# A change to a kernel

A Trainium2 kernel in raw Bass. Each change is traced through the code before it is run; then its result is given, and at the end why.

## The inputs

From the reference program:

~~~python
kernel_name = 'mk_gnn_ffn_d1_gnn_r8_54cc2d'
~~~

The reference program's inputs, by name, type and shape:

~~~text
x: float32 [12500, 256]
src: int32 [212500]
dst: int32 [212500]
edge_weight: float32 [212500]
L0_gnn_W: float32 [256, 256]
L0_gnn_b: float32 [256]
L0_ffn_gate_w: float32 [256, 8]
L0_ffn_gate_b: float32 [8]
L0_ffn_W1: float32 [8, 256, 512]
L0_ffn_b1: float32 [8, 512]
L0_ffn_W2: float32 [8, 512, 256]
L0_ffn_b2: float32 [8, 256]
~~~

## The kernel

This version passes the check below. Parts that the changes do not touch are left out, as marked.

~~~python
from contextlib import ExitStack
from dataclasses import dataclass, field
import concourse.bass as bass
from concourse import mybir
F32 = mybir.dt.float32
I32 = mybir.dt.int32
ALU = mybir.AluOpType
ACT = mybir.ActivationFunctionType
AX = mybir.AxisListType
P = 128
N, D = 12500, 256
E_EDGES = 212500
NX, H = 8, 512
KD = D // P
KH = H // P
EPS = 1e-5
CG = 8
GROUP = CG * P
NG = -(-E_EDGES // GROUP)
assert NG % 2 == 0
NCH = NG * CG
W = 80
WG = 64
MAX_WINDOWS = NG + N // WG + 1
R = 3
NT = -(-N // P)
LAST = N - (NT - 1) * P
NPAD = NT * P
# ... lines 29 to 33 left out
SIZES = tuple(n for e in EPOCH_SIZES for n in e)
assert sum(SIZES) == NT
PARTS = [(sum(SIZES[:k]), sum(SIZES[:k + 1])) for k in range(len(SIZES))]
PART_OF = [k for k, n in enumerate(SIZES) for _ in range(n)]
NK = len(PARTS)
NE = len(EPOCH_SIZES)
# ... lines 40 to 42 left out
XR = 16
XW = D + 2 * NX
C_CW, C_ID = D, D + NX
S = 16384
BLOCKS = S // P
EPOCH_ITEMS = [(2 * (min(N, b * P) - a * P) + NX * (P - 1)) // P for a, b in zip(EPOCH_TILES, EPOCH_TILES[1:])]
FIRST_ITEM = [sum(EPOCH_ITEMS[:m]) for m in range(NE + 1)]
NI = FIRST_ITEM[-1]
STAGE = 3 * P
STAGES = 3
# ... lines 53 to 58 stand in the diff
LBLOCKS = [(b, min(LB, LJ - b)) for b in range(0, LJ, LB)]
NLB = len(LBLOCKS)
LBUF = 6
# ... lines 62 to 64 left out
def ends_epoch(k):
    return k == NK - 1 or EPOCH_OF[k + 1] != EPOCH_OF[k]
# ... lines 67 to 82 left out
class Turn:
# ... lines 84 to 87 left out
    load_x: int = -1
    linear: int = -1
    gate: int = -1
    softmax: int = -1
    choose: int = -1
    place: int = -1
    refill: int = -1
# ... lines 95 to 101 stand in the diff
    combines: list = field(default_factory=list)
def plan(with_sums):
    turns = []
    seq = [-1, -1, -1]
    lin = gate = tau = 0
    part_done, sent_at = {}, {}
    soft_at, choose_at, place_at = {}, {}, {}
    send_next, item_next, fetch_next, result_at = 0, 0, 0, {}
    lin_at, gate_at, refill_at = {}, {}, {}
    while True:
# ... lines 112 to 116 left out
        busy = with_sums and tau < NG
# ... lines 118 to 129 left out
        if gate < NT and gate in lin_at and lin_at[gate] < tau:
            k = PART_OF[gate]
            if gate != PARTS[k][0] or k == 0 or place_at.get(k - 1, tau) < tau:
                t.gate = gate
                gate_at[gate] = tau
                gate += 1
        for k in range(NK):
            end = PARTS[k][1] - 1
            if k in choose_at and k not in place_at and choose_at[k] < tau:
                t.place = place_at[k] = tau
                t.place = k
# ... lines 141 to 156 stand in the diff
        for _ in range(n_steps):
            entering = -1
            if item_next < open_to:
                entering = item_next
                item_next += 1
            step = (*seq, entering)
            if any(i >= 0 for i in step):
                t.steps.append(step)
# ... lines 165 to 184 stand in the diff
    return sum(t.linear >= 0 for t in PLAN[:g + 2])
for _g in range(NG):
    assert PER_GROUP * _g + BAND + W <= (RING + freed_before(_g)) * P
for _turn in PLAN:
    if _turn.linear >= 0:
        assert group_of_tile(_turn.linear) <= PLAN.index(_turn) - 2
def build(nc, x, src, dst, wgt_in, first, last, gnn_wT_in, gnn_b, gate_w, gate_b, w1_in, b1_in, w2_in, b2, out):
    slots = nc.dram_tensor("slots", (NX * S, XW), F32, kind="Internal").ap()
    sums_d = nc.dram_tensor("sums_d", (P, KD, NPAD + WG), F32, kind="Internal").ap()
    results = nc.dram_tensor("results", (2 * NPAD + 2 * NX * P, D), F32, kind="Internal").ap()
    result_pairs = results[0:2 * NPAD].rearrange("(c n) f -> n c f", c=2)
    x1_d = nc.dram_tensor("x1_d", (N, D), F32, kind="Internal").ap()
    xhat = nc.dram_tensor("xhat", (N, D), F32, kind="Internal").ap()
    stages = [nc.dram_tensor(f"stage{i}", (STAGE, XW), F32, kind="Internal").ap() for i in range(STAGES)]
    blocks = slots.rearrange("(n p) f -> n p f", p=P)
    x_main, xhat_main = (a[0:P * LJ].rearrange("(p j) f -> p j f", p=P) for a in (x, xhat))
    with ExitStack() as s:
        sb = lambda name, shape, dt=F32: s.enter_context(nc.sbuf_tensor(name, shape, dt))
        ring = lambda name, n, shape, dt=F32: [sb(f"{name}{i}", shape, dt) for i in range(n)]
        sem = lambda name: s.enter_context(nc.semaphore(name))
        sems = lambda name, n: [sem(f"{name}{i}") for i in range(n)]
        B_SUM, B_TURN, B_XI, B_H0, B_H1, B_Y, B_NODE, B_GATE = [
            s.enter_context(nc.psum_tensor(f"bank{i}", [P, 512], F32)) for i in range(8)]
        B_H = B_H0, B_H1
        acc = sb("acc", [P, KD, RCOLS + W])
        w1, w2 = sb("w1", [P, W1B, KD, H]), sb("w2", [P, NX, KH, D])
        b1T, b2B = sb("b1T", [P, NX * KH]), sb("b2B", [P, NX, D])
        gnn_wT, gnn_bB = sb("gnn_wT", [P, KD, D]), sb("gnn_bB", [P, D])
        gate_wS, gate_bB = sb("gate_wS", [P, KD, NX]), sb("gate_bB", [P, NX])
# ... lines 214 to 220 stand in the diff
        flags, wide_f, wide = sb("flags", [1, 8]), sb("wide_f", [1, 1]), sb("wide", [1, 1], I32)
        rows = ring("rows", R, [P, CG, D])
        spread = ring("spread", 2, [P, CG, W])
        in_win, sums_n = sb("in_win", [P, CG]), sb("sums_n", [W, D])
        pre_rows = [a[:, 2 * i:2 * i + 2].rearrange("p e k n -> p (e k n)").rearrange("p (j f) -> p j f", f=D) for a in (w1, w2) for i in range(a.shape[1] // 2)]
        assert len(pre_rows) == LBUF
        pre_bn, pre_mv = ring("pre_bn", 2, [P, LB, 6]), ring("pre_mv", 2, [P, LB, 2])
# ... lines 228 to 231 left out
        x_t = ring("x_t", XB, [P, D])
# ... lines 233 to 235 left out
        xs = sb("xs", [P, XR, XW])
        xs_i = xs[:].bitcast(I32)
        xnT = sb("xnT", [P, KD, P])
        prob, prob2, mask1, mask2, cand, both, pos = (sb(n, [P, NTM, NX]) for n in ("prob", "prob2", "mask1", "mask2", "cand", "both", "pos"))
# ... lines 240 to 245 left out
        first_choice, sort_mask = sb("first_choice", [P, 2 * P]), ring("sort_mask", 2, [P, 2 * P])
        sorted_x = ring("sorted_x", 2, [P, 2, XW])
        queue_end = ring("queue_end", 2, [P, NX])
        round_i, end_i, up_i, block_i = sb("round_i", [P, NX], I32), sb("end_i", [1, NX], I32), sb("up_i", [1, NX], I32), sb("block_i", [1, NX], I32)
        block_f = ring("block_f", 2, [1, NX])
        new_n, upto_n, off, off_step = sb("new_n", [1, NX]), ring("upto_n", 2, [1, NX]), sb("off", [1, NX]), sb("off_step", [1, NX])
        item_iota, item_f = sb("item_iota", [1, NI]), sb("item_f", [1, NI])
        item_new, item_t, item_e_f = sb("item_new", [1, NI]), sb("item_t", [1, NI]), sb("item_e_f", [1, NI])
# ... lines 254 to 263 stand in the diff
        win_sums = xiT[0][:, :, 0:WG]
        src_in, src_rest, edges_in, base_in, last_in, wgt_loaded = sem("src_in"), sem("src_rest"), sem("edges_in"), sem("base_in"), sem("last_in"), sem("wgt_loaded")
        node_params, gate_params, w_in, b2_in, b1_in_sem = sem("node_params"), sem("gate_params"), sem("w_in"), sem("b2_in"), sem("b1_in")
        set_zero, set_iota, set_rest, dve_set, flag_set, pre_step = sem("set_zero"), sem("set_iota"), sem("set_rest"), sem("dve_set"), sem("flag_set"), sem("pre_step")
        pre_in, pre_out = sems("pre_in", LBUF), sems("pre_out", LBUF)
        pre_stats, pre_aggr, pre_root, pre_inv, pre_coef, pre_norm = (
            sem("pre_stats"), sem("pre_aggr"), sem("pre_root"), sem("pre_inv"), sem("pre_coef"), sem("pre_norm"))
        raw_stats, raw_aggr, raw_root, raw_inv, raw_coef, mean_out = (
            sem("raw_stats"), sem("raw_aggr"), sem("raw_root"), sem("raw_inv"), sem("raw_coef"), sem("mean_out"))
        rows_in, spread_ready = sems("rows_in", R), sem("spread_ready")
        summed, sums_n_ready, sums_turned, added, zeroed, folded = (
            sem("summed"), sem("sums_n_ready"), sem("sums_turned"), sem("added"), sem("zeroed"), sem("folded"))
        x_in, x_biased, lin_summed, x1_ready, x1_out = sems("x_in", XB), sem("x_biased"), sem("lin_summed"), sem("x1_ready"), sems("x1_out", XB)
        ln_stats, ln_aggr, ln_root, coef_ready, xn_ready = sem("ln_stats"), sem("ln_aggr"), sem("ln_root"), sem("coef_ready"), sem("xn_ready")
        xn_turned, xnT_ready, logits_done = sem("xn_turned"), sem("xnT_ready"), sem("logits_done")
        exp_ready, exp_done, mask_ready, ranked, gate_free, routed, listed, route_step = (
            sem("exp_ready"), sem("exp_done"), sem("mask_ready"), sem("ranked"), sem("gate_free"), sem("routed"), sem("listed"), sem("route_step"))
        blank_out, tails_in = sem("blank_out"), sem("tails_in")
        half_mask, mask_set, sort_done, sorted_ready, staged, runs_in = (
# ... lines 283 to 290 stand in the diff
        block = s.enter_context(nc.Block())
        in_idx = [xs_i[:, q, 0:CG] for q in range(2)]
# ... lines 293 to 296 left out
        def valid_rows(t):
            return LAST if t == NT - 1 else P
# ... lines 299 to 313 left out
        def _(pool):
# ... lines 315 to 319 left out
            def gather(g):
                q = g % R
                for c in range(CG):
                    pool.indirect_dma_start(rows[q][:, c, :], None, x if g < RAW else xhat,
                                            bass.IndirectOffsetOnAxis(ap=src_t[:, g * CG + c:g * CG + c + 1], axis=0)).then_inc(rows_in[q], 16)
# ... lines 325 to 341 left out
                           allow_small_or_imprecise_dtypes=True).then_inc(set_rest, 1)
            gather(1)
# ... lines 344 to 351 stand in the diff
                        if t.gather >= R:
                            pool.wait_ge(summed, t.gather - R + 1)
# ... lines 354 to 356 left out
                    for i in t.results:
                        scatter_result(i)
            def general():
# ... lines 360 to 362 left out
                with pool.Fori(0, NG // 2) as v:
                    for q in range(2):
                        pool.wait_ge(idx_ready, v * 2 + q + 1)
                        pool.sem_inc(rows_begun, 1)
                        for c in range(CG):
                            pool.indirect_dma_start(
                                rows[q][:, c, :], None, xhat,
                                bass.IndirectOffsetOnAxis(ap=in_idx[q][:, c:c + 1], axis=0)).then_inc(rows_in[q], 16)
            either(pool, turns, general)
        @block.sync
        def _(sp):
# ... lines 374 to 388 left out
            sp.dma_start(last_i[:], last).then_inc(last_in, 16)
            sp.dma_start(dst_rel[:].bitcast(I32), dst).then_inc(edges_in, 16)
# ... lines 391 to 399 left out
            def load_x(t):
                n = valid_rows(t)
                if t >= XB:
                    sp.wait_ge(xn_ready, t - XB + 1)
                    sp.wait_ge(x1_out[t % XB], 16 * (t // XB))
                sp.dma_start(x_t[t % XB][0:n, :], x[t * P:t * P + n, :]).then_inc(x_in[t % XB], 16)
            for t in range(XB):
                load_x(t)
            sp.wait_ge(dve_set, 2)
            for e in range(NX):
                sp.dma_start(blocks[(e + 1) * BLOCKS - 1], empty[:]).then_inc(blank_out, 16)
# ... lines 411 to 425 stand in the diff
                sp.wait_ge(routed, k + 1)
                at = loaded_row(sp, run_ends[k % 2][:, j].rearrange("p c e -> p (c e)"))
                sp.wait_ge(staged[t % STAGES], 16 * (t // STAGES + 1))
                if t:
                    sp.wait_ge(runs_in, 16 * NX * t)
                if t in EPOCH_TILES[1:]:
                    sp.wait_ge(tails_in, 16 * NX * EPOCH_OF[k])
                for e in range(NX):
                    a = nc.s_assert_within(at[e], 0, 2 * P, skip_runtime_bounds_check_because="a sum of a tile's counts")
                    b = nc.s_assert_within(at[NX + e], 0, NX * S - 2 * P, skip_runtime_bounds_check_because="S holds every token")
                    sp.dma_start(slots[bass.ds(b, P), :], stages[t % STAGES][bass.ds(a, P), :]).then_inc(runs_in, 16)
            def fill_tails(k):
                sp.wait_ge(runs_in, 16 * NX * PARTS[k][1])
                for e in range(NX):
                    at = sp.value_load(end_i[:, e:e + 1], min_val=0, max_val=NX * S - 2 * P)
                    sp.dma_start(slots[bass.ds(at, P), :], blank[:]).then_inc(tails_in, 16)
            def load_xi(i):
                k = part_of_item(i)
                if i == 0 or part_of_item(i - 1) != k:
                    sp.wait_ge(listed, k + 1)
                    sp.wait_ge(runs_in, 16 * NX * PARTS[k][1])
# ... lines 447 to 454 left out
                if i >= XI:
                    sp.wait_ge(y_ready, i - XI + 1)
                sp.dma_start(xi[i % XI][:], blocks[bass.ds(b, 1)].rearrange("o p f -> p (o f)")).then_inc(xi_in[i % XI], 16)
                if i >= W1B:
# ... lines 459 to 476 stand in the diff
                if t >= 4:
                    sp.wait_ge(lin_summed, t - 3)
# ... lines 479 to 482 left out
            def turns(plan, fast):
                for t in plan:
                    if t.prep >= 0:
# ... lines 486 to 513 stand in the diff
                    store_rows(b)
                clear = acc[:].rearrange("p k n -> p (k n)")
                flat = sums_d.rearrange("p k n -> p (k n)")
                cols, size = KD * (RCOLS + W), KD * (NPAD + WG)
# ... lines 518 to 542 left out
        def _(pe):
            pe.wait_ge(set_rest, 1)
            pe.wait_ge(dve_set, 1)
            def turn_sums(g):
# ... lines 547 to 549 left out
                for k in range(KD):
                    done = nc.tensor.transpose(B_TURN[:, k * W:(k + 1) * W], sums_n[:, k * P:(k + 1) * P], ident[0:W, 0:W])
                done.then_inc(sums_turned, 1)
            def sums(g):
                q = g % R
                pe.wait_ge(rows_in[q], 16 * CG * (g // R + 1))
                pe.wait_ge(spread_ready, g + 1)
                if g:
                    pe.wait_ge(sums_n_ready, g)
                for c in range(CG):
                    done = nc.tensor.matmul(B_SUM[0:W, 0:D], spread[g % 2][:, c, :], rows[q][:, c, :],
                                            start=c == 0, stop=c == CG - 1)
                if g < RAW:
                    for c in range(CG):
                        done = nc.tensor.matmul(B_SUM[0:W, D:D + 1], spread[g % 2][:, c, :], minus8[:, c:c + 1],
                                                start=c == 0, stop=c == CG - 1)
                done.then_inc(summed, 1)
            def linear(t, fast):
                if fast:
                    pe.wait_ge(added, group_of_tile(t) + 1)
                    if t % RING == 0 and t:
                        pe.wait_ge(folded, t // RING)
                else:
                    pe.wait_ge(refilled[t % 4], 16 * (t // 4 + 1))
                if t == 0:
# ... lines 575 to 595 stand in the diff
                if t:
                    pe.wait_ge(xnT_ready, t)
                if k and t == PARTS[k][0]:
                    pe.wait_ge(gate_free, k)
                for b in range(KD):
                    done = nc.tensor.transpose(B_GATE[:, D + b * P:D + (b + 1) * P], xs[:, t % XR, b * P:(b + 1) * P], ident[:])
                done.then_inc(xn_turned, 1)
            def logits(t):
                j = t - PARTS[PART_OF[t]][0]
                pe.wait_ge(xnT_ready, t + 1)
                if t == 0:
                    pe.wait_ge(gate_params, 32)
                for b in range(KD):
                    done = nc.tensor.matmul(B_GATE[:, j * NX:(j + 1) * NX], xnT[:, b, :], gate_wS[:, b, :],
                                            start=b == 0, stop=b == KD - 1)
                done.then_inc(logits_done, 1)
            def rank(k):
                n = SIZES[k] * NX
                pe.wait_ge(mask_ready, k + 1)
                chosen = both[:, 0:SIZES[k], :].rearrange("p t e -> p (t e)")
                nc.tensor.matmul(B_GATE[:, 0:n], below[:], chosen, start=True, stop=True)
                nc.tensor.matmul(B_GATE[:, n:2 * n], ones[:], chosen, start=True, stop=True).then_inc(ranked, 1)
            def turn_xi(i):
                pe.wait_ge(xi_in[i % XI], 16 * (i // XI + 1))
                if i:
                    pe.wait_ge(xiT_ready, i)
                for b in range(KD):
                    done = nc.tensor.transpose(B_XI[:, b * P:(b + 1) * P], xi[i % XI][:, b * P:(b + 1) * P], ident[:])
                done.then_inc(xi_turned, 1)
            def up(i):
                pe.wait_ge(w1_in_sem[i % W1B], 16 * (i // W1B + 1))
                pe.wait_ge(xiT_ready, i + 1)
                if i >= 2:
                    pe.wait_ge(hT_ready, i - 1)
                for j in range(KH):
                    for b in range(KD):
                        done = nc.tensor.matmul(B_H[i % 2][:, j * P:(j + 1) * P], w1[:, i % W1B, b, j * P:(j + 1) * P], xiT[i % 2][:, b, :],
                                                start=b == 0, stop=b == KD - 1)
                done.then_inc(h_summed, 1)
            def down(i):
                if i == 0:
                    pe.wait_ge(w_in, 16 * NX)
                pe.wait_ge(listed, part_of_item(i) + 1)
                e = pe.value_load(item_e[:, i:i + 1], min_val=0, max_val=NX - 1)
                pe.wait_ge(hT_ready, i + 1)
                if i:
                    pe.wait_ge(y_ready, i)
                for j in range(KH):
                    done = nc.tensor.matmul(B_Y[:, 0:D], hT[i % 2][:, j, :], w2[:, bass.ds(e, 1), j, :].rearrange("p o f -> p (o f)"),
                                            start=j == 0, stop=j == KH - 1)
                done.then_inc(y_summed, 1)
            def step_down(a, c):
                if a >= 0:
                    down(a)
# ... lines 650 to 679 stand in the diff
                        step_down(a, c)
            def general():
                with pe.Fori(0, NG // 2) as v:
                    for q in range(2):
                        w0 = pe.value_load(win_start[:, bass.ds(v * 2 + q, 1)], min_val=0, max_val=MAX_WINDOWS)
                        w_end = pe.value_load(win_start[:, bass.ds(v * 2 + q + 1, 1)], min_val=1, max_val=MAX_WINDOWS)
                        with pe.Fori(w0, w_end) as w:
                            pe.wait_ge(rows_in[q], v * (16 * CG) + 2 * 16 * CG)
                            pe.wait_ge(win_spread, w + 1)
                            for k in range(KD):
                                for c in range(CG):
                                    done = nc.tensor.matmul(B_SUM[:, k * WG:(k + 1) * WG], rows[q][:, c, k * P:(k + 1) * P],
                                                            spread[0][:, c, 0:WG], start=c == 0, stop=c == CG - 1)
                            done.then_inc(win_summed, 1)
            either(pe, turns, general)
        @block.scalar
        def _(act):
            def normalise_rows(b):
                q, (_, n) = b % LBUF, LBLOCKS[b]
                act.wait_ge(pre_coef, b + 1)
                for j in range(n):
                    done = nc.scalar.activation(pre_rows[q][:, j, :], pre_rows[q][:, j, :], ACT.Identity,
                                                bias=pre_shift[:, q, j:j + 1], scale=pre_rstd[:, q, j:j + 1])
                if b == NLB - 1:
                    done = nc.scalar.activation(pre_rows[q][0:LREST, n, :], pre_rows[q][0:LREST, n, :], ACT.Identity,
                                                bias=pre_shift[0:LREST, q, n:n + 1], scale=pre_rstd[0:LREST, q, n:n + 1])
                done.then_inc(pre_norm, 1)
# ... lines 707 to 714 left out
            def load_weights():
# ... lines 716 to 719 left out
                act.dma_start(b2B[:].rearrange("p e f -> p (e f)"), b2.rearrange("e f -> (e f)").partition_broadcast(P)).then_inc(b2_in, 16)
                act.dma_start(b1T[:], b1_in).then_inc(b1_in_sem, 16)
            act.wait_ge(dve_set, 1)
            def copy_sums(g):
# ... lines 724 to 726 left out
                if g < RAW:
                    nc.scalar.activation(mean_n[:], B_SUM[0:W, D:D + 1], ACT.Copy).then_inc(mean_out, 1)
                    act.wait_ge(mean_out, g + 1)
                    nc.scalar.activation(sums_n[:], B_SUM[0:W, 0:D], ACT.Identity, bias=mean_n[:]).then_inc(sums_n_ready, 1)
                else:
                    nc.scalar.activation(sums_n[:], B_SUM[0:W, 0:D], ACT.Copy).then_inc(sums_n_ready, 1)
            def normalise(t):
                if t >= XR:
                    act.wait_ge(sort_done, 2 * (t - XR) + 2)
                act.wait_ge(coef_ready, t + 1)
                nc.scalar.activation(xs[:, t % XR, 0:D], x_t[t % XB][:], ACT.Identity,
                                     bias=shift[t % XB][:], scale=rstd[t % XB][:]).then_inc(xn_ready, 1)
            def copy_sorted(t, h):
# ... lines 740 to 746 stand in the diff
                    act.wait_ge(logits_done, t)
                nc.scalar.activation(xnT[:].rearrange("p k n -> p (k n)"), B_GATE[:, D:2 * D], ACT.Copy).then_inc(xnT_ready, 1)
            def exponent(k):
                act.wait_ge(exp_ready, k + 1)
                nc.scalar.activation(prob[:, 0:SIZES[k], :], prob[:, 0:SIZES[k], :], ACT.Exp).then_inc(exp_done, 1)
            def copy_xiT(i):
# ... lines 753 to 755 left out
                nc.scalar.activation(xiT[i % 2][:].rearrange("p k n -> p (k n)"), B_XI[:, 0:D], ACT.Copy).then_inc(xiT_ready, 1)
            def gelu(i):
# ... lines 758 to 760 left out
                e = act.value_load(item_e[:, i:i + 1], min_val=0, max_val=NX - 1)
                act.wait_ge(h_summed, i + 1)
                if i >= 2:
                    act.wait_ge(y_summed, i - 1)
                for j in range(KH):
                    done = nc.scalar.activation(hT[i % 2][:, j, :], B_H[i % 2][:, j * P:(j + 1) * P], ACT.Gelu,
                                                bias=b1T[:, bass.ds(e * KH + j, 1)])
                done.then_inc(hT_ready, 1)
            def turns(plan, fast):
# ... lines 770 to 784 stand in the diff
                        normalise_rows(t.prep)
                    for _, _, c, _ in t.steps[:1]:
# ... lines 787 to 795 stand in the diff
                        if c >= 0:
# ... lines 797 to 802 stand in the diff
                for b in range(NLB):
                    block_root(b)
                    normalise_rows(b)
                load_weights()
                with act.Fori(0, NG // 2) as v:
                    for q in range(2):
                        act.wait_ge(win_group, v * 2 + q + 1)
                        nc.scalar.activation(in_idx[q], src_t[:, bass.ds((v * 2 + q) * CG, CG)], ACT.Copy).then_inc(idx_ready, 1)
            either(act, turns, general)
        @block.vector
        def _(dve):
            nc.vector.memset(eps[:], EPS)
            nc.vector.memset(acc[:], 0.0)
# ... lines 816 to 823 stand in the diff
                nc.vector.memset(keep_et[n][:], 1.0)
            nc.vector.memset(blank[:], 0.0).then_inc(dve_set, 1)
# ... lines 826 to 860 left out
            nc.vector.tensor_scalar(empty[:, C_ID:], blank[:, C_ID:], float(NX * P), None, op0=ALU.add).then_inc(dve_set, 1)
# ... lines 862 to 867 left out
            def moments(b):
# ... lines 869 to 871 left out
                for m, j in some:
                    done = nc.vector.bn_stats(pre_bn[b % 2][0:m, j, :], pre_rows[q][0:m, j, :])
                done.then_inc(pre_stats, 1)
# ... lines 875 to 877 left out
                for m, j in some:
                    done = nc.vector.bn_aggr(pre_mv[b % 2][0:m, j, :], pre_bn[b % 2][0:m, j, :])
                done.then_inc(pre_aggr, 1)
# ... lines 881 to 889 left out
            def raw_moments(g):
                q = g % R
                dve.wait_ge(rows_in[q], 16 * CG * (g // R + 1))
                for c in range(CG):
                    done = nc.vector.bn_stats(bn8[:, c, :], rows[q][:, c, :])
                done.then_inc(raw_stats, 1)
                dve.wait_ge(raw_stats, g + 1)
                for c in range(CG):
                    done = nc.vector.bn_aggr(mv8[:, c, :], bn8[:, c, :])
                done.then_inc(raw_aggr, 1)
# ... lines 900 to 908 left out
            def spread_group(g):
                if g >= 2:
                    dve.wait_ge(summed, g - 1)
                for c in range(CG):
                    done = nc.vector.tensor_scalar(spread[g % 2][:, c, :], iota_w[:], dst_rel[:, g * CG + c:g * CG + c + 1],
                                                   w8[:, c:c + 1] if g < RAW else wgt[:, g * CG + c:g * CG + c + 1],
                                                   op0=ALU.is_equal, op1=ALU.mult)
                done.then_inc(spread_ready, 1)
# ... lines 917 to 926 left out
            def fold(m, n_added):
                dve.wait_ge(added, n_added)
                nc.vector.tensor_tensor(acc[:, :, 0:W], acc[:, :, 0:W], acc[:, :, RCOLS:], op=ALU.add).then_inc(folded, 1)
# ... lines 930 to 958 left out
            steps = [0]
# ... lines 960 to 967 left out
            def softmax(k):
# ... lines 969 to 975 left out
            def choose(k):
# ... lines 977 to 1001 left out
            def place(k):
# ... lines 1003 to 1006 left out
                end_old, end = queue_end[k % 2], queue_end[1 - k % 2]
# ... lines 1008 to 1015 left out
                if k >= 2:
                    dve.wait_ge(runs_in, 16 * NX * PARTS[k - 2][1])
                    dve.wait_ge(half_mask, PARTS[k - 2][1])
                    dve.wait_ge(mask_set, PARTS[k - 2][1])
# ... lines 1020 to 1025 left out
                nc.vector.tensor_tensor(flat_ps, offs, B_GATE[:, 0:n * NX], op=ALU.add).then_inc(gate_free, 1)
# ... lines 1027 to 1042 left out
            def mask_choices(t):
                k = PART_OF[t]
                j = t - PARTS[k][0]
                at = [place_f[k % 2][:, c, j:j + 1] for c in range(2)]
                if t:
                    dve.wait_ge(mask_set, t)
                if t >= 2:
                    dve.wait_ge(sort_done, 2 * (t - 2) + 2)
                nc.vector.tensor_scalar(first_choice[:], iota_s[:], at[0], None, op0=ALU.is_equal).then_inc(half_mask, 1)
                dve.wait_ge(half_mask, t + 1)
                nc.vector.scalar_tensor_tensor(sort_mask[t % 2][:], iota_s[:], at[1], first_choice[:],
                                               op0=ALU.is_equal, op1=ALU.add).then_inc(mask_set, 1)
# ... lines 1055 to 1090 left out
                                        op0=ALU.arith_shift_right).then_inc(listed, 1)
            def result(i):
                if i == 0:
# ... lines 1094 to 1115 stand in the diff
                for t in plan:
                    if 0 <= t.sums < RAW:
# ... lines 1118 to 1123 stand in the diff
                        fold(t.linear // RING, group_of_tile(t.linear) + 1)
                    if 0 <= t.sums < RAW:
                        raw_coefficients(t.sums)
                    if t.sums >= 0:
                        spread_group(t.sums)
# ... lines 1129 to 1135 left out
                    if t.linear >= 0:
                        node(t.linear, fast)
                        n_clear += fast
                    for u in t.combines:
                        combine(u)
                    if t.softmax >= 0:
                        softmax(t.softmax)
                    if t.choose >= 0:
# ... lines 1144 to 1151 stand in the diff
            def general():
                for b in range(NLB):
                    moments(b)
# ... lines 1155 to 1157 left out
                with dve.Fori(0, NG // 2) as v:
                    for q in range(2):
# ... lines 1160 to 1165 left out
                        with dve.Fori(w0, w_end) as w:
                            dve.wait_ge(win_ready, w + g + 2)
                            for c in range(CG):
                                done = nc.vector.tensor_scalar(spread[0][:, c, 0:WG], iota_w[:, 0:WG], in_win[:, c:c + 1],
                                                               wgt[:, bass.ds(g * CG + c, 1)], op0=ALU.is_equal, op1=ALU.mult)
                            done.then_inc(win_spread, 1)
# ... lines 1172 to 1180 left out
def layout(inputs):
# ... lines 1182 to 1185 left out
    w1, w2 = np.asarray(inputs["L0_ffn_W1"]), np.asarray(inputs["L0_ffn_W2"])
# ... lines 1187 to 1217 left out
~~~

## The check

Each version is built for the chip and then run in the instruction-level simulator with its race detector on. The run must end, and the outputs must be finite and agree with the reference within bounds. A version can fail by a data race, a semaphore race, a deadlock, NaN or inf, wrong values, a read of memory that it has not written, or a refusal by the build. The simulator fills memory that was never written with NaN and refuses most reads of bytes that still belong to an earlier tile.

## Change 1, to the kernel above

~~~diff
--- before.py
+++ after.py
@@ -53,6 +53,8 @@
 XI = 6
 XB = 3
 W1B = 4
+YB = 4
+CB = 6
 LB = 8
 LJ = N // P
 LREST = N - LJ * P
@@ -95,7 +97,7 @@
     mask: int = -1
     sort: int = -1
     stage: int = -1
-    runs: int = -1
+    stores: list = field(default_factory=list)
     steps: list = field(default_factory=list)
     results: list = field(default_factory=list)
     fetches: list = field(default_factory=list)
@@ -141,16 +143,16 @@
             elif k in soft_at and k not in choose_at and soft_at[k] < tau:
                 choose_at[k] = tau
                 t.choose = k
-            elif k not in soft_at and gate_at.get(end, tau) < tau:
+            elif k not in soft_at and gate_at.get(end, tau + 1) <= tau:
                 soft_at[k] = tau
                 t.softmax = k
-        if turns:
-            t.sort, t.stage, t.runs = turns[-1].mask, turns[-1].sort, turns[-1].stage
-        if send_next < NT and place_at.get(PART_OF[send_next], tau + 1) <= tau:
-            t.mask = send_next
+        if send_next < NT and place_at.get(PART_OF[send_next], tau) < tau:
+            t.mask = t.sort = send_next
             send_next += 1
-        if t.runs >= 0 and t.runs == PARTS[PART_OF[t.runs]][1] - 1:
-            sent_at[PART_OF[t.runs]] = tau
+        if turns and turns[-1].sort >= 0:
+            t.stage = turns[-1].sort
+            if t.stage == PARTS[PART_OF[t.stage]][1] - 1:
+                sent_at[PART_OF[t.stage]] = tau
         open_to = max([sure_items(k) for k in sent_at if sent_at[k] < tau], default=0)
         waiting = open_to - item_next
         n_steps = (1 + (waiting > 6 and tau % 2 == 0)) if busy else 1 if NK - 1 not in sent_at else 3
@@ -165,20 +167,21 @@
             seq = [*seq[1:], entering]
         if turns and 0 <= turns[-1].linear < NT - XB:
             t.load_x = turns[-1].linear + XB
+        for back in turns if not busy else turns[:-1]:
+            t.results += [s[0] for s in back.steps if s[0] >= 0 and s[0] not in result_at]
         if turns:
-            t.results = [s[0] for s in turns[-1].steps if s[0] >= 0]
-            t.combines = turns[-1].fetches
+            t.combines, t.stores = turns[-1].fetches, turns[-1].combines
         for i in t.results:
             result_at[i] = tau
         for _ in range(1 if busy else 2):
             if fetch_next < NT:
                 m = EPOCH_OF[PART_OF[fetch_next]]
-                if result_at.get(FIRST_ITEM[m + 1] - 1, tau) < tau - (1 if busy else 0):
+                if result_at.get(FIRST_ITEM[m + 1] - 1, tau) < tau - (2 if busy else 0):
                     t.fetches.append(fetch_next)
                     fetch_next += 1
         turns.append(t)
         tau += 1
-        if t.combines and t.combines[-1] == NT - 1:
+        if t.stores and t.stores[-1] == NT - 1:
             return turns
 PLAN, PLAN_GENERAL = plan(True), plan(False)
 def freed_before(g):
@@ -214,7 +217,7 @@
         ident, below, ones = sb("ident", [P, P]), sb("below", [P, P]), sb("ones", [P, P])
         iota_w, part_iota, valid, beyond = sb("iota_w", [P, W]), sb("part_iota", [P, 1]), sb("valid", [P, 1]), sb("beyond", [P, 1])
         rev, id_base, id_t = sb("rev", [P, NX]), sb("id_base", [P, NTM]), sb("id_t", [P, NTM])
-        result_i = ring("result_i", 2, [P, 1], I32)
+        result_i = ring("result_i", YB, [P, 1], I32)
         src_t, dst_rel, wgt = sb("src_t", [P, NCH], I32), sb("dst_rel", [P, NCH]), sb("wgt", [P, NCH])
         base_i, base_m, last_i, base_f = sb("base_i", [1, NG], I32), sb("base_m", [1, NG], I32), sb("last_i", [1, NG], I32), sb("base_f", [1, NG])
         win_start = sb("win_start", [1, NG + 1], I32)
@@ -254,10 +257,10 @@
         item_be = sb("item_be", [1, NI, 2], I32)
         item_b, item_e = item_be[:, :, 0], item_be[:, :, 1]
         blank = sb("blank", [P, XW])
-        got, res = ring("got", 2, [P, 2, D]), ring("res", 2, [P, D])
+        got, res = ring("got", CB, [P, 2, D]), ring("res", CB, [P, D])
         xi = ring("xi", XI, [P, XW])
         empty = xi[0]
-        xiT, hT, y_sb = ring("xiT", 2, [P, KD, P]), ring("hT", 2, [P, KH, P]), ring("y_sb", 2, [P, D])
+        xiT, hT, y_sb = ring("xiT", 2, [P, KD, P]), ring("hT", 2, [P, KH, P]), ring("y_sb", YB, [P, D])
         hT_flat = [a[:].rearrange("p k n -> p (k n)") for a in hT]
         base_b, iota_g = hT_flat[0][:, 0:NG].bitcast(I32), hT_flat[0][0:1, NG:2 * NG]
         wins_i, wins_f = hT_flat[1][0:1, 0:NG].bitcast(I32), hT_flat[1][0:1, NG:2 * NG]
@@ -283,8 +286,8 @@
             sem("half_mask"), sem("mask_set"), sem("sort_done"), sem("sorted_ready"), sems("staged", STAGES), sem("runs_in"))
         xi_in, w1_in_sem, xi_turned, xiT_ready, h_summed, hT_ready, y_summed, y_biased, y_ready, y_out, result_i_ready = (
             sems("xi_in", XI), sems("w1_in", W1B), sem("xi_turned"), sem("xiT_ready"), sem("h_summed"), sem("hT_ready"),
-            sem("y_summed"), sem("y_biased"), sem("y_ready"), sems("y_out", 2), sem("result_i_ready"))
-        got_in, res_in, half_added, res_ready, res_out = sems("got_in", 2), sems("res_in", 2), sem("half_added"), sem("res_ready"), sems("res_out", 2)
+            sem("y_summed"), sem("y_biased"), sem("y_ready"), sems("y_out", YB), sem("result_i_ready"))
+        got_in, res_in, half_added, res_ready, res_out = sems("got_in", CB), sems("res_in", CB), sem("half_added"), sem("res_ready"), sems("res_out", CB)
         idx_ready, rows_begun, win_ready, win_spread, win_summed, win_loaded, win_added, win_stored, win_group, cleared = (
             sem("idx_ready"), sem("rows_begun"), sem("win_ready"), sem("win_spread"), sem("win_summed"), sem("win_loaded"), sem("win_added"), sem("win_stored"), sem("win_group"), sem("cleared"))
         refilled = sems("refilled", 4)
@@ -344,8 +347,8 @@
             pool.wait_ge(src_rest, 16)
             def scatter_result(i):
                 pool.wait_ge(y_ready, i + 1)
-                pool.indirect_dma_start(results, bass.IndirectOffsetOnAxis(ap=result_i[i % 2][:], axis=0),
-                                        y_sb[i % 2][:], None).then_inc(y_out[i % 2], 16)
+                pool.indirect_dma_start(results, bass.IndirectOffsetOnAxis(ap=result_i[i % YB][:], axis=0),
+                                        y_sb[i % YB][:], None).then_inc(y_out[i % YB], 16)
             def turns(plan, fast):
                 for t in plan:
                     if t.gather >= 2:
@@ -411,15 +414,6 @@
             for a in stages:
                 sp.dma_start(a[2 * P:], blank[:]).then_inc(blank_out, 16)
             sp.wait_ge(blank_out, 16 * (NX + STAGES))
-            def store_x1(t):
-                n = valid_rows(t)
-                sp.wait_ge(x1_ready, t + 1)
-                sp.dma_start(x1_d[t * P:t * P + n, :], x_t[t % XB][0:n, :]).then_inc(x1_out[t % XB], 16)
-            def store_sorted(t):
-                if t >= STAGES:
-                    sp.wait_ge(runs_in, 16 * NX * (t - STAGES + 1))
-                sp.wait_ge(sorted_ready, 2 * t + 2)
-                sp.dma_start(stages[t % STAGES][0:2 * P].rearrange("(h p) f -> p h f", p=P), sorted_x[t % 2][:]).then_inc(staged[t % STAGES], 16)
             def copy_runs(t):
                 k = PART_OF[t]
                 j = t - PARTS[k][0]
@@ -459,18 +453,18 @@
                     sp.wait_ge(h_summed, i - W1B + 1)
                 sp.dma_start(w1[:, i % W1B], w1_in[:, bass.ds(e, 1)].rearrange("p o k h -> p (o k) h")).then_inc(w1_in_sem[i % W1B], 16)
             def load_results(t, first):
-                n, b = valid_rows(t), t % 2
+                n, b = valid_rows(t), t % CB
                 if first:
                     last = FIRST_ITEM[EPOCH_OF[PART_OF[t]] + 1]
-                    for q in range(2):
-                        sp.wait_ge(y_out[q], 16 * len(range(q, last, 2)))
+                    for q in range(YB):
+                        sp.wait_ge(y_out[q], 16 * len(range(q, last, YB)))
                 sp.wait_ge(x1_out[t % XB], 16 * (t // XB + 1))
-                if t >= 2:
-                    sp.wait_ge(res_out[b], 16 * (t // 2))
+                if t >= CB:
+                    sp.wait_ge(res_out[b], 16 * (t // CB))
                 sp.dma_start(res[b][0:n, :], x1_d[t * P:t * P + n, :]).then_inc(res_in[b], 16)
                 sp.dma_start(got[b][0:n], result_pairs[t * P:t * P + n]).then_inc(got_in[b], 16)
             def store_out(t):
-                n, b = valid_rows(t), t % 2
+                n, b = valid_rows(t), t % CB
                 sp.wait_ge(res_ready, t + 1)
                 sp.dma_start(out[t * P:t * P + n, :], res[b][0:n, :]).then_inc(res_out[b], 16)
             def refill(t):
@@ -486,28 +480,24 @@
                         load_ahead(t.prep + 4)
                     if t.refill >= 0:
                         refill(t.refill)
-                    if t.stage >= 0:
-                        store_sorted(t.stage)
-                    if t.runs >= 0:
-                        copy_runs(t.runs)
-                        k = PART_OF[t.runs]
-                        if t.runs == PARTS[k][1] - 1 and ends_epoch(k):
-                            fill_tails(k)
-                    if t.load_x >= 0:
-                        load_x(t.load_x)
+                    for u in t.stores:
+                        store_out(u)
                     for step in t.steps:
                         if step[3] >= 0:
                             load_xi(step[3])
-                    for u in t.combines:
-                        store_out(u)
                     for u in t.fetches:
                         load_results(u, u in EPOCH_TILES)
-                    if t.linear >= 0:
-                        store_x1(t.linear)
+                    if t.load_x >= 0:
+                        load_x(t.load_x)
                     if t.prep >= 0:
                         store_rows(t.prep)
-                for b in range(2):
-                    sp.wait_ge(res_out[b], 16 * (NT // 2))
+                    if t.stage >= 0:
+                        copy_runs(t.stage)
+                        k = PART_OF[t.stage]
+                        if t.stage == PARTS[k][1] - 1 and ends_epoch(k):
+                            fill_tails(k)
+                for b in range(CB):
+                    sp.wait_ge(res_out[b], 16 * len(range(b, NT, CB)))
             def general():
                 for b in range(NLB):
                     load_ahead(b + 4)
@@ -575,21 +565,16 @@
                     pe.wait_ge(node_params, 32)
                 else:
                     pe.wait_ge(x1_ready, t)
-                if n_sorted[0]:
-                    pe.wait_ge(sorted_ready, 2 * n_sorted[0])
-                n_linear[0] = t + 1
                 for k in range(KD):
                     done = nc.tensor.matmul(B_NODE[:, 0:D], tile(t)[:, k, :], gnn_wT[:, k, :], start=k == 0, stop=k == KD - 1)
                 done.then_inc(lin_summed, 1)
             def sort(t, h):
                 if h == 0:
                     pe.wait_ge(mask_set, t + 1)
-                pe.wait_ge(x1_ready, n_linear[0])
                 if t or h:
                     pe.wait_ge(sorted_ready, 2 * t + h)
-                nc.tensor.matmul(B_NODE[:, 0:XW], sort_mask[t % 2][:, h * P:(h + 1) * P], xs[:, t % XR, :],
+                nc.tensor.matmul(B_TURN[:, KD * W:KD * W + XW], sort_mask[t % 2][:, h * P:(h + 1) * P], xs[:, t % XR, :],
                                  start=True, stop=True).then_inc(sort_done, 1)
-            n_linear, n_sorted = [0], [0]
             def turn_node(t):
                 k = PART_OF[t]
                 pe.wait_ge(xn_ready, t + 1)
@@ -650,30 +635,28 @@
                 if c >= 0:
                     turn_xi(c)
             def turns(plan, fast):
-                n_linear[0] = n_sorted[0] = 0
                 for t in plan:
                     for _, b, _, _ in t.steps[:1]:
                         if b >= 0:
                             up(b)
                     if t.add >= 0:
                         turn_sums(t.add)
+                    if t.gate >= 0:
+                        turn_node(t.gate)
+                    if t.linear >= 0:
+                        linear(t.linear, fast)
+                    for a, _, c, _ in t.steps[:1]:
+                        step_down(a, c)
+                    if t.gate >= 0:
+                        logits(t.gate)
+                    if t.place >= 0:
+                        rank(t.place)
                     if t.sort >= 0:
                         sort(t.sort, 0)
-                    if t.gate >= 0:
-                        turn_node(t.gate)
-                    for a, _, c, _ in t.steps[:1]:
-                        step_down(a, c)
+                    if t.sums >= 0:
+                        sums(t.sums)
                     if t.sort >= 0:
                         sort(t.sort, 1)
-                        n_sorted[0] = t.sort + 1
-                    if t.linear >= 0:
-                        linear(t.linear, fast)
-                    if t.gate >= 0:
-                        logits(t.gate)
-                    if t.choose >= 0:
-                        rank(t.choose)
-                    if t.sums >= 0:
-                        sums(t.sums)
                     for a, b, c, _ in t.steps[1:]:
                         if b >= 0:
                             up(b)
@@ -740,7 +723,16 @@
                 act.wait_ge(sort_done, 2 * t + h + 1)
                 if t >= 2 and h == 0:
                     act.wait_ge(staged[(t - 2) % STAGES], 16 * ((t - 2) // STAGES + 1))
-                nc.scalar.activation(sorted_x[t % 2][:, h, :], B_NODE[:, 0:XW], ACT.Copy).then_inc(sorted_ready, 1)
+                nc.scalar.activation(sorted_x[t % 2][:, h, :], B_TURN[:, KD * W:KD * W + XW], ACT.Copy).then_inc(sorted_ready, 1)
+            def store_sorted(t):
+                if t >= STAGES:
+                    act.wait_ge(runs_in, 16 * NX * (t - STAGES + 1))
+                act.wait_ge(sorted_ready, 2 * t + 2)
+                act.dma_start(stages[t % STAGES][0:2 * P].rearrange("(h p) f -> p h f", p=P), sorted_x[t % 2][:]).then_inc(staged[t % STAGES], 16)
+            def store_x1(t):
+                n = valid_rows(t)
+                act.wait_ge(x1_ready, t + 1)
+                act.dma_start(x1_d[t * P:t * P + n, :], x_t[t % XB][0:n, :]).then_inc(x1_out[t % XB], 16)
             def copy_xnT(t):
                 act.wait_ge(xn_turned, t + 1)
                 if t:
@@ -770,15 +762,18 @@
                 for t in plan:
                     if t.add >= 0:
                         copy_sums(t.add)
+                    if t.stage >= 0:
+                        copy_sorted(t.stage, 1)
+                        store_sorted(t.stage)
                     if 0 <= t.sums < RAW:
                         raw_group_root(t.sums)
                     if t.prep >= 0:
                         block_root(t.prep)
+                    if t.choose >= 0:
+                        exponent(t.choose)
                     for _, b, _, _ in t.steps[:1]:
                         if b >= 0:
                             gelu(b)
-                    if t.sort >= 0:
-                        copy_sorted(t.sort, 0)
                     if t.gate >= 0:
                         copy_xnT(t.gate)
                     if t.prep >= 0:
@@ -787,9 +782,7 @@
                         if c >= 0:
                             copy_xiT(c)
                     if t.sort >= 0:
-                        copy_sorted(t.sort, 1)
-                    if t.softmax >= 0:
-                        exponent(t.softmax)
+                        copy_sorted(t.sort, 0)
                     for _, b, c, _ in t.steps[1:]:
                         if b >= 0:
                             gelu(b)
@@ -797,6 +790,7 @@
                             copy_xiT(c)
                     if t.linear >= 0:
                         normalise(t.linear)
+                        store_x1(t.linear)
                     if t.prep == NLB - 1:
                         load_weights()
             def general():
@@ -816,8 +810,6 @@
             nc.vector.memset(item_f[:], 0.0)
             nc.vector.memset(xs[:], 0.0)
             nc.vector.memset(keep_te[:], 1.0)
-            for a in got + res:
-                nc.vector.memset(a[:], 0.0)
             for a in pre_mv:
                 nc.vector.memset(a[:], 1.0)
             for n in keep_et:
@@ -1094,22 +1086,22 @@
                     dve.wait_ge(b2_in, 16)
                 dve.wait_ge(listed, part_of_item(i) + 1)
                 e = dve.value_load(item_e[:, i:i + 1], min_val=0, max_val=NX - 1)
-                if i >= 2:
-                    dve.wait_ge(y_out[i % 2], 16 * (i // 2))
+                if i >= YB:
+                    dve.wait_ge(y_out[i % YB], 16 * (i // YB))
                 dve.wait_ge(y_summed, i + 1)
-                nc.vector.tensor_copy(result_i[i % 2][:], xi[i % XI][:, bass.ds(e + C_ID, 1)]).then_inc(result_i_ready, 1)
-                nc.vector.tensor_tensor(y_sb[i % 2][:], B_Y[:, 0:D], b2B[:, bass.ds(e, 1), :].rearrange("p o f -> p (o f)"),
+                nc.vector.tensor_copy(result_i[i % YB][:], xi[i % XI][:, bass.ds(e + C_ID, 1)]).then_inc(result_i_ready, 1)
+                nc.vector.tensor_tensor(y_sb[i % YB][:], B_Y[:, 0:D], b2B[:, bass.ds(e, 1), :].rearrange("p o f -> p (o f)"),
                                         op=ALU.add).then_inc(y_biased, 1)
                 dve.wait_ge(y_biased, i + 1)
-                nc.vector.tensor_scalar(y_sb[i % 2][:], y_sb[i % 2][:], xi[i % XI][:, bass.ds(e + C_CW, 1)], None,
+                nc.vector.tensor_scalar(y_sb[i % YB][:], y_sb[i % YB][:], xi[i % XI][:, bass.ds(e + C_CW, 1)], None,
                                         op0=ALU.mult).then_inc(y_ready, 1)
             def combine(t):
-                b = t % 2
-                dve.wait_ge(res_in[b], 16 * (t // 2 + 1))
-                dve.wait_ge(got_in[b], 16 * (t // 2 + 1))
-                nc.vector.tensor_tensor(res[b][:], res[b][:], got[b][:, 0, :], op=ALU.add).then_inc(half_added, 1)
+                n, b = valid_rows(t), t % CB
+                dve.wait_ge(res_in[b], 16 * (t // CB + 1))
+                dve.wait_ge(got_in[b], 16 * (t // CB + 1))
+                nc.vector.tensor_tensor(res[b][0:n], res[b][0:n], got[b][0:n, 0, :], op=ALU.add).then_inc(half_added, 1)
                 dve.wait_ge(half_added, t + 1)
-                nc.vector.tensor_tensor(res[b][:], res[b][:], got[b][:, 1, :], op=ALU.add).then_inc(res_ready, 1)
+                nc.vector.tensor_tensor(res[b][0:n], res[b][0:n], got[b][0:n, 1, :], op=ALU.add).then_inc(res_ready, 1)
             def turns(plan, fast):
                 steps[0] = 0
                 n_clear = 0
@@ -1118,6 +1110,8 @@
                         raw_moments(t.sums)
                     if t.prep >= 0:
                         moments(t.prep)
+                    if t.mask >= 0:
+                        mask_choices(t.mask)
                     if t.add >= 0:
                         add_group(t.add, n_clear)
                     if fast and t.linear > 0 and t.linear % RING == 0:
@@ -1144,8 +1138,6 @@
                         choose(t.choose)
                     if t.place >= 0:
                         place(t.place)
-                    if t.mask >= 0:
-                        mask_choices(t.mask)
                     for a, _, _, _ in t.steps[1:]:
                         if a >= 0:
                             result(a)
~~~

### Trace

1. Hunks in order.
 - Constants `YB = 4`, `CB = 6`; `Turn.runs` becomes `stores`.
 - Plan: softmax may share the last gate's turn. Mask and sort share a turn after place. Stage (and runs) come one turn later. Results are delayed to two turns back while busy. Stores follow combines by a turn.
 - Rings `result_i`, `y_sb`, `y_out` go to 4; `got`, `res`, `got_in`, `res_in`, `res_out` go to 6.
 - SP loses `store_x1` and `store_sorted` to ACT, and its turn is reordered.
 - PE `linear` and `sort` lose their mutual waits. Sort output moves from `B_NODE` to `B_TURN[:, KD*W:KD*W+XW]`. `rank` moves to the place turn.
 - ACT: `copy_sorted` reads `B_TURN`, half 1 runs a turn later, and `exponent` moves to the choose turn.
 - DVE: the `got`/`res` memsets go, `combine` works on `0:n`, and `mask_choices` moves ahead of `add_group`.

2. Is the new PSUM slice legal? KD*W = 160 and XW = 256+16 = 272, so columns are 160 to 432 of 512, one bank. `turn_sums` writes columns 0 to 160, so the bytes are disjoint. Each sort matmul is a single `start=True, stop=True`, and the transposes accumulate nothing, so cleared written-bits lose no sum.

3. Ring of 4 for results: can DVE starve? In busy turns take an even turn T with items i, i+1, then T+1 with i+2, then T+2 with i+3, i+4. `result(i+4)` waits `y_out[i%4]` for i's scatter, which Pool issues in turn T+2. That scatter needs only `y_ready` i+1, already given. After busy, three steps a turn: i+4 in the next turn needs i's scatter, issued in that same turn, and its inputs are ready. Lists stay ascending and `not in result_at` prevents repeats. No cycle appears; the gather's wait is on older `summed` values.

4. Ring of 6 for combines: fetches of t, t+1 in turn T are combined in T+1 and stored in T+2. t+6 is fetched at T+3 after `res_out[b] >= 16*(t//6)`, whose store SP issued earlier. The final wait `16 * len(range(b, NT, CB))` matches NT = 98: 17 for b = 0, 1 and 16 for the rest.

5. Do the removed memsets expose NaN? The last tile has 12500 - 97*128 = 84 rows. Both loads fill `[0:n]`, both adds touch `0:n`, and the store takes `0:n`. Nothing unwritten is read.

6. `store_x1` on ACT: it waits `x1_ready` t+1. `load_x` of the next user waits `xn_ready` and `x1_out[t % XB]`, so the slot is protected. `store_sorted` waits `sorted_ready` 2t+2 and `runs_in` for t-3. `copy_sorted(t, 0)` waits `staged` of t-2 before overwriting `sorted_x[t % 2]`. `copy_runs(t)` waits `runs_in` 16*NX*t before issuing, so counts from different tiles never mix.

7. Deadlock check on one turn. PE `sort(t,0)` needs `mask_set` from early in the DVE turn. ACT copies half 0 late. PE `sort(t,1)` needs that copy and ACT's earlier work; `sums` before it needs only DVE's `spread_ready`. `rank` needs `mask_ready`, set by choose in an earlier turn. Softmax in the gate's turn needs `logits`, which PE issues without awaiting softmax. `exponent` needs `exp_ready` from an earlier turn. No loop is visible.

8. Is `B_TURN` ordered as a bank? It now has four kinds of access: PE `turn_sums` writes, the DVE `add_group` read of the turned sums, PE `sort` writes, and the ACT `copy_sorted` read. The Trainium skill (PSUM) says two engines on one bank and quadrant at once collide even at disjoint columns, so byte disjointness does not settle this. All four cover overlapping quadrants.

9. ACT read against PE `turn_sums`. ACT's turn is `copy_sums(t.add)`, then `copy_sorted(t.stage, 1)`. PE's turn is `up`, then `turn_sums(t.add)`, then more. `turn_sums` consumes `sums_n`, whose producer is the `copy_sums` that ACT runs just before reading `B_TURN[:, 160:432]`. PE's next wait on the read's result is `sorted_ready` 2t+h in `sort`, after `turn_sums`. Its interior has three omitted lines; its printed tail only increments `sums_turned`. For a middle turn with stage = 20, the ACT read yields `sorted_ready` 42, and PE first asks for 42 at `sort(21,0)`, later in the turn. `up` waits `xiT_ready` i+1 and `hT_ready` i-1, both from earlier ACT work. So the 128-partition read and the transposes can start together.

10. DVE read against PE `sort(t,0)`. DVE now runs `mask_choices(t.mask)`, giving `mask_set` t+1, and then `add_group(t.add)`. PE's `sort(t,0)` waits exactly `mask_set` t+1 and `sorted_ready` 2t. Does anything earlier on PE cover the add? `linear` waits `added` for `group_of_tile`, asserted at most turn-2, and `x1_ready` of the previous linear. `down` waits `y_ready` of the previous item. `rank` waits `mask_ready`. In most turns none proves that this turn's add is done. `sums` waits `spread_ready`, which follows the add on DVE, but it comes after `sort(t,0)`; that covers only half 1.

11. How was sharing handled elsewhere? In `B_GATE`, `turn_node` writes columns D and up yet waits `gate_free`, and `copy_xnT` waits `logits_done`. `B_NODE` had `x1_ready` and `sorted_ready` waits, now dropped. Disjoint columns in `B_TURN` have no such pair.

12. Space: `got` grows by 8 KiB, `res` by 4, `y_sb` by 2 per partition. `RCOLS` and several buffers are omitted, so no total can be formed.

13. Weighing: rings, DMA counts and partial rows hold. The weak place is `B_TURN`, where two cross-engine pairs are unordered at bank granularity, the ACT half-1 read beside `turn_sums` being the closest in time. Expected failure is a PSUM bank conflict once sorting overlaps the sums. The remaining doubt is whether an omitted line in `turn_sums` or the checker's granularity absorbs it.

Verdict before the run: it fails with a data race (chance of passing: 40 in 100).

### Result

The version failed with a data race.

~~~text
PsumBankConflict: PSUM bank conflict (core 0): DVE READ(bank1) and the earlier PE WRITE(bank1) both use PSUM bank 1, partitions 0-31, and nothing orders them: the earlier instruction is PE instruction #365 and engine DVE is only synchronized with PE instructions through #358.
Prior Instruction I-40211 :  PE Matmult wait:S[mask_set]>=1 out=[dt.float32@bank1_set+160:[[512, 128], [1, 272]]] in=[dt.float32@xs_set:[[4352, 128], [1, 272]], dt.float32@sort_mask0_set:[[256, 128], [1, 128]]] start_tensor_calc=True stop_tensor_calc=True tile_size=(128, 128) tile_position=(0, 0)  update:S[sort_done]++1
Current Instruction I-97440 : DVE TensorTensor out=[dt.float32@acc_set:R[DVE_tmp_97443][[2208, 128], [1104, 2], [1, 80]]] in=[dt.float32@acc_set:R[DVE_tmp_97443][[2208, 128], [1104, 2], [1, 80]], dt.float32@bank1_set:[[512, 128], [1, 160]]] op=AluOpType.add  update:S[added]++1
~~~

## Trying a fix

Step 10 found it: bank1 is `B_TURN`, PE #365 is `sort(0, 0)`, waiting only for `mask_set`, and DVE, synchronized through #358, is the add reading columns 0 to 160. PE must await that `added`. Step 9's pair, `turn_sums` beside `copy_sorted`, needs `sorted_ready` as well.

~~~diff
--- before.py
+++ after.py
@@ -641,4 +641,6 @@
                             up(b)
                     if t.add >= 0:
+                        if t.stage >= 0:
+                            pe.wait_ge(sorted_ready, 2 * t.stage + 2)
                         turn_sums(t.add)
                     if t.gate >= 0:
@@ -653,4 +655,6 @@
                         rank(t.place)
                     if t.sort >= 0:
+                        if t.add >= 0:
+                            pe.wait_ge(added, t.add + 1)
                         sort(t.sort, 0)
                     if t.sums >= 0:
~~~

PE now separates all users of the bank: the half-1 copy precedes `turn_sums`, the add precedes `sort(t, 0)`, and through PE the DVE and ACT reads are ordered too. ACT's copy needs only the previous turn's sort, and the add needs this turn's `turn_sums`, so no cycle is seen. The counts match `t.stage` and `t.add`. The remaining risk is a second fault in the moved DMA issues or the omitted lines, hidden by this early stop. Chance of passing: 80 in 100.

The patched version passed the check.

The pass confirms that the two waits together clear the reported conflict; step 9's wait was not tested alone, and the patched version was not run on a chip. The patch cures the fault. It gives up running `sort(t, 0)` beside the same turn's add. "PE must await that `added`" is too strong: issuing `mask_choices` after `add_group` again would also put the add before `mask_set`, though that version was not run.

## Why change 1 failed

The deciding rule is in the Trainium skill's PSUM page: accesses by two engines to one bank and quadrant have to be ordered, even at disjoint columns. Before the change the sort wrote `B_NODE`, where `pe.wait_ge(x1_ready, n_linear[0])` and linear's `sorted_ready` wait kept the users apart. By the same page, an overlap on a chip raises PSUM_COLLISION and can corrupt the read, so a chip would be harmed when the two coincide.

The trace in hindsight. The forecast was right, and step 10 decided it. Step 7 is false in "`sums` before it needs only DVE's `spread_ready`": `sums` also waits `rows_in[q]` and, for g above 0, `sums_n_ready` g from ACT. Step 3 is loose in "After busy, three steps a turn": `n_steps` stays 1 until the last part is in `sent_at`, and only then becomes 3. Step 4 gives the wait for t+6 as "16*(t//6)"; for that tile the code waits for `16 * (t // CB)` with its own number, which is 16*(t//6 + 1), and that count does include the store of t. Step 11 is too broad in "now dropped": `linear` keeps `pe.wait_ge(x1_ready, t)`, and only sort's `x1_ready` wait and linear's `sorted_ready` wait went. Step 13 counts two cross-engine pairs and leaves out a third, ACT's `copy_sorted` read beside DVE's `add_group` read, which no printed wait orders; the PSUM page counts reads against reads too. In the patched version PE's two waits, with `sort_done` and `sums_turned`, likely order that pair as well, as far as left-out lines of `add_group` allow. Step 13 called the ACT read beside `turn_sums` "closest in time"; the message names step 10's pair instead, and no run reported step 9's pair. Steps 9 and 10 leaned on unprinted lines of `turn_sums` and `add_group`. The failing run settles the doubt about granularity: the checker works by bank and partitions, not by columns, and no hidden wait ordered step 10's pair.

To carry over. When a change moves a matmul output into free columns of a PSUM bank that another engine reads or writes, look for an order, by a direct wait or through a third engine, between every cross-engine pair of accesses that share a quadrant of that bank, and recheck it when the instruction that releases the matmul is issued ahead of the read.
